# A change to a kernel

A Trainium2 kernel in raw Bass. Each change is traced through the code before it is run; then its result is given, and at the end why.

## The inputs

From the reference program:

~~~python
kernel_name = 'mk_xattn_seq_d2_seqx_r2_ca45b9'
~~~

The reference program's inputs, by name, type and shape:

~~~text
x: float32 [8, 512, 512]
ctx_1024: float32 [8, 512, 512]
L0_xattn_Wq: float32 [512, 512]
L0_xattn_Wk: float32 [512, 512]
L0_xattn_Wv: float32 [512, 512]
L1_xattn_gq: float32 [512]
L1_xattn_bq: float32 [512]
L1_xattn_gkv: float32 [512]
L1_xattn_bkv: float32 [512]
L1_xattn_Wq: float32 [512, 512]
L1_xattn_Wkv: float32 [512, 1024]
L1_xattn_Wproj: float32 [512, 512]
L1_xattn_bproj: float32 [512]
L1_xattn_gm: float32 [512]
L1_xattn_bm: float32 [512]
L1_xattn_W1: float32 [512, 2048]
L1_xattn_b1: float32 [2048]
L1_xattn_W2: float32 [2048, 512]
L1_xattn_b2: float32 [512]
~~~

## The kernel

This version passes the check below. Parts that the changes do not touch are left out, as marked.

~~~python
import numpy as np
import concourse.bass as bass
from concourse import mybir
F32 = mybir.dt.float32
F32R = mybir.dt.float32r
ACT = mybir.ActivationFunctionType
ALU = mybir.AluOpType
AX = mybir.AxisListType
P = 128
T = 512
D = 512
F = 2048
B = 8
NH = 16
DK = D // NH
FC = D // P
TC = T // P
HC = F // P
G = P // DK
SCALE = float(DK) ** -0.5
EPS = 1e-5
KQ = 3 * DK
KM = KQ + 1
VW = 2 * DK + 1
CH = NH * TC
NP = B + 1
STACK_DMAS = 4
PLACE_DMAS = 2
ROW_DMAS = TC
NCOLS = 6 * FC + HC
GQ, BQ, GKV, BKV, GM, BM = range(6)
SHIFT = 7
WEIGH = 9
POOL_CHUNK = 2
STACK_AHEAD = 5
PRE = 6
COST = {"a": 2.0, "tg": 2.0, "ht": 2.0}
def parts_of(kind):
    return 1 if kind in COST else 4
class Plan:
    def __init__(self):
        self.ticks = 0
        self.s_at, self.t_at, self.pv_at = {}, {}, {}
        self.fill = {}
        self.tick_of_s, self.tick_of_pv = {}, {}
        self.bursts, self.by_chunk = {}, {}
        self.units, self.no, self.starts, self.ends, self.hi_no = [], {}, {}, {}, {}
        self.his = 0
        self.build()
    def unit_number(self, u):
        if u not in self.no:
            self.no[u] = len(self.units)
            self.units.append(u)
            if u[0] in ("a", "k", "q", "v", "ht"):
                self.hi_no[u] = self.his
                self.his += 1
        return self.no[u]
    def spread(self, ticks, units, front=False, behind=False):
        todo = [(u, i, COST.get(u[0], 12.0) / parts_of(u[0])) for u in units for i in range(parts_of(u[0]))]
        places = [(t, p) for t in ticks for p in ((0,) if front else (2,) if behind else (0, 1, 2))]
        total, done, at = sum(x[2] for x in todo), 0.0, 0
        for u, i, cost in todo:
            self.unit_number(u)
            at = min(len(places) - 1, int((done + cost / 2) * len(places) / total))
            t, p = places[at]
            self.fill.setdefault((t, p), []).append((*u, i))
            if i == 0:
                self.starts[u] = t
            done += cost
            if i == parts_of(u[0]) - 1:
                self.ends[u] = (t, p)
    def core(self, first, last, tick):
        for s in range(first, last):
            at = tick + s - first
            self.s_at[at], self.t_at[at + SHIFT], self.pv_at[at + WEIGH] = s, s, s
            self.tick_of_s[s], self.tick_of_pv[s] = at, at + WEIGH
    def build(self):
        spread = self.spread
        for t, units in enumerate(([("a", 0, c) for c in range(FC)], [("a", 1, c) for c in range(FC)],
                                   [("k", 0, 0)], [("q", 0, 0)], [("v", 0, 0), ("v", 0, 1)],
                                   [("v", 0, 2), ("v", 0, 3)])):
            spread([t], units, front=True)
        t0 = PRE
        self.core(0, CH, t0)
        spread(range(t0, t0 + 9), [(kind, 0, g) for g in range(1, G) for kind in "kq"])
        def keys_values(b):
            units = []
            for c in range(4):
                units += [("k", b + 1, c), ("v", b + 1, c)]
                if b + 1 < B:
                    units.append(("a", 3 + b, c))
            return units
# ... lines 93 to 116 left out
        def second(n, group):
            return [("y2", n, 4 * group + t) for t in range(TC)]
        def hidden(n, group):
            return [("hid", n, 4 * group + c) for c in range(4)]
        def burst(tick, n, group, units):
            self.bursts.setdefault(tick, []).append((n, group))
            spread([tick], units, front=True)
        def by_chunk(tick, n, group):
            self.by_chunk.setdefault(tick, []).append((n, group))
# ... lines 126 to 174 left out
    def end(self, *u):
        return self.ends[u][0]
PLAN = Plan()
NO = PLAN.no
TICKS = PLAN.ticks
def listed(pairs):
    out = {}
    for t, x in pairs:
        out.setdefault(t, []).append(x)
    return out
EVACUATED = {}
# ... lines 186 to 188 left out
NORMS = [("y", b) for b in range(B)] + [("x", b) for b in range(B)] + [("h", n) for n in range(1, NP)]
NORM_NO = {u: i for i, u in enumerate(NORMS)}
KQ_NO = {u: i for i, u in enumerate(u for u in PLAN.units if u[0] in ("k", "q"))}
V_NO = {u: i for i, u in enumerate(u for u in PLAN.units if u[0] == "v")}
GELUS = sorted([*PLAN.bursts.items(), *PLAN.by_chunk.items()])
GELU_NO = {u: i for i, u in enumerate(u for t, us in GELUS for u in us)}
G_HALVES = listed([(t + (1 + c if t < PLAN.base[NP] else 0), (n, group, c))
                   for t, us in GELUS for n, group in us for c in range(4)])
STAGED = [("y", b) for b in range(B)] + [("x", b) for b in range(1, B)]
STAGE_NO = {u: i for i, u in enumerate(STAGED)}
def transposed(kind, b):
    return ("a", 2 + b if kind == "y" else 10 + b, FC - 1)
def ready(*u):
    return NO[u] + 1
def emptied(*u):
    t, p = PLAN.ends[u]
    return t + (p == 2)
def norm_ticks(kind, i):
    if kind == "y" or i and kind == "x":
        at = PLAN.end("a", (2 if kind == "y" else 10) + i, 0) - 6
        if i == 0:
# ... lines 210 to 218 left out
def norm_tables():
    stats, deviations, scales = [], [], []
    for u in NORMS:
        a, b, c = norm_ticks(*u)
        stats += [(at, (*u, t)) for t, at in enumerate(a)]
        deviations.append((b, u))
        scales += [(at, (*u, t)) for t, at in enumerate(c)]
    return listed(stats), listed(deviations), listed(scales)
STATS, DEVIATIONS, SCALES = norm_tables()
def group_tick(n, g):
    return PLAN.tick_of_pv[n * CH + (g + 1) * G * TC - 1]
def is_last_group(n, g):
    return g == G - 1 and n in (0, NP - 1)
INVERTS, JOINS = [], []
for _n in range(NP):
# ... lines 234 to 244 left out
INVERTS, JOINS = listed(INVERTS), listed(JOINS)
WHOLE = ["wk", "wv", "wq"]
WHOLE_LOAD = {"wk": 0, "wv": PRE + 3, "wq": PRE + 11}
WHOLE_HI = listed([(PRE + 1, "wk"), (PRE + 5, "wv"), (PRE + 14, "wq")])
WHOLE_LO = listed([(PRE + 1 + c // 2, ("wk", c)) for c in range(FC)] + [(PRE + 5 + c // 2, ("wv", c))
                  for c in range(FC)] + [(PRE + 14 + c // 2, ("wq", c)) for c in range(FC)])
PIECES = 16
def piece_tick(i):
    return PRE + 19 + 5 * i if i < PIECES // 2 else PLAN.base[1] + 4 + 5 * (i - PIECES // 2)
PIECE_SPLIT = listed([(piece_tick(i), i) for i in range(PIECES)])
X_SUMS = listed([(norm_ticks("x", b)[0][0] - (4 if b > 2 else 3) + t if b > 1 else PLAN.gap + 3, (b, t)) for b in range(1, B) for t in range(TC)])
RES_SUMS = listed([(PLAN.base[n + 1] + (4 if n == 1 else 3) + t, (n, t)) for n in range(1, NP) for t in range(TC)])
BIAS_AT = PLAN.base[2] + 2
WO_AT = PLAN.base[1] + 48
# ... lines 259 to 262 left out
        at = PLAN.tick_of_s[h * TC]
        n, g = h // NH, h % NH // G
        stored = max(PLAN.end("k", n, g), PLAN.end("q", n, g)) + 1
        heads.append((max(at - STACK_AHEAD, stored), h))
        rows.append((at + TC, h))
        at = PLAN.tick_of_pv[h * TC + TC - 1]
        places.append((at + (4 if h % G == 0 else 1), h))
    for n in range(NP):
        for g in range(G):
            at = PLAN.tick_of_pv[n * CH + g * G * TC] - 12
            values.append((max(at, max(PLAN.end("v", n, c) for c in range(TC)) + 1), (n, g)))
    for u in PLAN.units:
        if u[0] in ("k", "q", "v"):
            stores.append((PLAN.end(*u) + 1, u))
    for kind, b in STAGED[2:]:
        i = STAGE_NO[kind, b]
        freed = PLAN.end(*transposed(*STAGED[i - 2])) + 1
        stage.append((max(freed, norm_ticks(kind, b)[0][0] - (4 if kind == "y" else 9)), (kind, b)))
    for n in range(1, NP):
        res.append((PLAN.base[n + 1] - (40 if n == 1 else 0), n))
        if n < NP - 1:
            outs.append((PLAN.end("y2", n, 15) + 1, (n, -1)))
        else:
            outs += [(PLAN.end("y2", n, 12 + t) + 1, (n, t)) for t in range(TC)]
    return [listed(x) for x in (heads, rows, places, values, stores, stage, res, outs)]
HEADS, ROWS, PLACES, VALUES, STORES, STAGE_LOADS, RES_LOADS, OUT_STORES = sync_tables()
W1_RING, W2_RING = 4, 6
W1_PIECES = [(n, c) for n in range(1, NP) for c in range(HC)]
def freed_by(kind, j):
    if kind == "w1":
        return ("hid", *W1_PIECES[j - W1_RING]) if j >= W1_RING else None
    if j < W2_RING:
        return None
    n, c = W1_PIECES[j - W2_RING]
    return ("y2", n, c // 4 * 4 + TC - 1)
def weight_tables():
    early, late = [], []
    for j, (n, c) in enumerate(W1_PIECES):
        for kind in ("w1", "w2"):
            u = freed_by(kind, j)
            freed = PLAN.end(*u) + 1 if u else 0
            if kind == "w1":
                at = PLAN.starts["hid", n, c] - 6
            else:
                at = PLAN.starts["y2", n, c // 4 * 4] - 12 + 2 * (c % 4)
            at = max(freed, at)
            if at < PLAN.base[NP]:
                early.append((at, (kind, j)))
            else:
                late.append((NO[u], PLAN.end(*u), (kind, j)))
    return listed(early), listed([(at, x) for _, at, x in sorted(late)])
W_LOADS, LATE_W_LOADS = weight_tables()
def by_vector(j):
    h, c = divmod(j, TC)
    return (TC - 1) * h + (c if c >= POOL_CHUNK else c + 1)
def xattn_program(nc, x, ctx, l0wq, l0wk, l0wv, wq, wk, wv, wo, w1, w2, cols, bproj, b2, ident, out):
    def scratch(name, shape):
        return nc.dram_tensor(name, shape, F32, kind="Internal").ap()
    kd = scratch("k_scratch", (NP, D, 2, T))
    qd = scratch("q_scratch", (NP, D, 2, T))
    vd = scratch("v_scratch", (NP, G, P, TC, G * VW))
    w1d = scratch("w1_scratch", (HC, P, FC * 2 * P))
    w2d = scratch("w2_scratch", (HC, P, 2 * D))
    place = [-(-nc.sbuf_base // 64) * 64]
    def sb(name, shape, dt, at=None):
        size = 4 * int(np.prod(shape[1:]))
        if at is None:
            at = place[0]
            place[0] += -(-size // 64) * 64
        return nc.alloc_sbuf_tensor_at(name, shape, dt, offset=at)
    q_st = sb("q_st", [P, G, T], F32R)
    k_st = sb("k_st", [P, G, T], F32R)
    v_s = sb("v_s", [P, 2, TC, G, VW], F32R)
    p_at = place[0]
    p_hi = sb("p_hi", [P, TC, T], F32R)
    p_lo = sb("p_lo", [P, TC, T], F32R)
    o_ab = sb("o_ab", [P, 2, T], F32)
    o_a, o_b = o_ab[:, 0], o_ab[:, 1]
    rs = sb("rs", [P, T], F32)
    rs_t = sb("rs_t", [P, T], F32)
    o_raw = sb("o_raw", [P, 2, T], F32)
    p_full = sb("p_full", [P, T], F32)
    b2_s = sb("b2_s", [P, D], F32)
    bp_s = sb("bp_s", [P, D], F32)
    id_s = sb("id_s", [P, P], F32)
    col_s = sb("col_s", [P, NCOLS], F32)
    negmax = sb("negmax", [P, 2, 32], F32R)
    negmax_t = sb("negmax_t", [P, 2, 32], F32)
    rinv = sb("rinv", [P, T // DK], F32)
    stats = sb("stats", [P, TC, 6], F32)
    mv = sb("mv", [P, 2, TC, 2], F32)
    var_e = sb("var_e", [P, TC], F32)
    rstd = sb("rstd", [P, 2, TC], F32)
    m_mean = sb("m_mean", [P, TC], F32)
    shift = sb("shift", [P, 2, TC], F32)
    m_half = sb("m_half", [P, TC], F32)
    eps_s = sb("eps_s", [P, TC], F32)
    tgt2_at = place[0]
    tgt2 = sb("tgt2", [P, TC, D], F32)
    wo_at = place[0]
    wo_s = sb("wo_s", [P, 2, FC, D], F32R)
    oT_at = place[0]
    oT = sb("oT", [P, 2, FC, T], F32R)
    xres_at = place[0]
    xres_a = sb("xres_a", [P, TC, D], F32)
    xres_b_at = place[0]
    xres_b = sb("xres_b", [P, TC, D], F32)
    place[0] = xres_b_at + 4 * 2 * NH * VW
    ht_at = place[0]
    ht = sb("ht", [P, TC, D], F32)
    hT_at = place[0]
    hT = sb("hT", [P, 2, FC, T], F32R)
    g_at = place[0]
    g_s = sb("g_s", [P, 2, 2, 4, T], F32R)
    h_at = place[0]
    h_st = sb("h_st", [P, 4, T], F32)
    w2_at = place[0]
    w2_r = sb("w2_r", [P, W2_RING, 2, D], F32R)
    w1_at = place[0]
    w1_r = sb("w1_r", [P, W1_RING, FC, 2, P], F32R)
    assert place[0] <= nc.sbuf_usable_end, (place[0], nc.sbuf_usable_end)
    xres = [xres_a, xres_b]
    l0wk_s = sb("l0wk_s", [P, 2, FC, D], F32R, at=wo_at)
    l0wv_s = sb("l0wv_s", [P, 2, FC, D], F32R, at=oT_at)
    l0wq_s = sb("l0wq_s", [P, 2, FC, D], F32R, at=hT_at)
    wq_s = sb("wq_s", [P, 2, FC, D], F32R, at=hT_at)
    wk_s = sb("wk_s", [P, 2, FC, D], F32R, at=w1_at)
    wv_s = sb("wv_s", [P, 2, FC, D], F32R, at=h_at + 4 * 2 * TC * D)
    l0wk_raw = sb("l0wk_raw", [P, FC, D], F32, at=tgt2_at)
    l0wq_raw = sb("l0wq_raw", [P, FC, D], F32, at=p_at)
    l0wv_raw = sb("l0wv_raw", [P, FC, D], F32, at=p_at + 4 * TC * T)
    whole_raw = sb("whole_raw", [P, FC, D], F32, at=tgt2_at)
    w1_raw = sb("w1_raw", [P, 2, 2, D], F32, at=tgt2_at)
    w2_raw = sb("w2_raw", [P, 2, 2, D], F32, at=ht_at)
# ... lines 397 to 404 left out
    def col(k, c):
        return col_s[:, FC * k + c:FC * k + c + 1]
    ps_s = nc.alloc_psum_tensor("ps_s", [P, 2, T], F32)
    ps_t = nc.alloc_psum_tensor("ps_t", [P, 2, T], F32)
    ps_o = nc.alloc_psum_tensor("ps_o", [P, T], F32)
    ps_d = nc.alloc_psum_tensor("ps_d", [P, 3, T], F32)
    def bank(u):
        return ps_d[:, NO[u] % 3]
# ... lines 413 to 444 left out
    p_exp = sem("p_exp")
    p_split = sem("p_split")
    p_pool_split = sem("p_pool_split")
    pv_done = sem("pv_done")
    o_moved = sem("o_moved")
# ... lines 450 to 472 left out
    def rows(dram, b):
        return dram[b].rearrange("(c p) d -> p c d", p=P)
    def staged_src(kind, b):
        return rows(ctx if kind == "y" else x, b)
    whole_dram = {"wk": wk, "wv": wv, "wq": wq}
    whole_s = {"wk": wk_s, "wv": wv_s, "wq": wq_s}
    def piece_view(i, a):
        if i < PIECES // 2:
            return piece_out[:, i % 2].rearrange("p c (k a j) -> p c k a j", k=FC, a=2)[:, :, :, a]
        return piece_out[:, i % 2].rearrange("p c (a j) -> p c a j", a=2)[:, :, a]
    def piece_in(i):
        if i < PIECES // 2:
            return w1_raw[:, i % 2].rearrange("p c (k j) -> p c k j", k=FC)
        return w2_raw[:, i % 2]
    def source(kind, i):
        if kind == "h":
            return xres[i % 2]
        return xt0 if (kind, i) == ("x", 0) else stage[:, STAGE_NO[kind, i] % 2]
# ... lines 491 to 493 left out
    def _(sp):
        def load_stack(h):
            n, g, k = h // NH, h % NH // G, h % G
            own = slice(h % NH * DK, h % NH * DK + DK)
            if h >= G:
                sp.wait_ge(t_ready, (h - G) * TC + TC)
            if k == 0:
                for u in (("k", n, g), ("q", n, g)):
                    i = KQ_NO[u]
                    sp.wait_ge(kq_stored[i % 2], 16 * (i // 2 + 1))
            k_hi = kd[n, own, 0].unsqueeze(1).broadcast_to([DK, 2, T])
            for dst, src in ((q_st[0:2 * DK, k], qd[n, own]), (k_st[0:2 * DK, k], k_hi),
                             (q_st[2 * DK:KQ, k], qd[n, own, 0]), (k_st[2 * DK:KQ, k], kd[n, own, 1])):
                sp.dma_start(dst.bitcast(F32), src).then_inc(stack_loaded[k], 16)
        def load_row(h):
            sp.wait_ge(max_turned, h + 1)
            for c in range(TC):
                sp.dma_start(q_st[KQ:KM, h % G, c * P:c * P + P].bitcast(F32),
                             negmax_t[c:P:32, h % 2]).then_inc(row_loaded[h % 2], 16)
        def place_head(h):
            j, done = h % G, h // G
            q = slice(j * DK, j * DK + DK)
            sp.wait_ge(o_moved, h + 1)
            if done:
                sp.wait_ge(o_joined, done)
            if h == 0:
                sp.wait_ge(consts_set, 4)
            sp.dma_start(o_ab[q], o_raw[0:2 * DK, h % 2]).then_inc(o_placed[j], 16)
            sp.dma_start(rs[q.start:q.start + 1], o_raw[2 * DK:VW, h % 2]).then_inc(o_placed[j], 16)
        def load_values(n, g):
            i = n * G + g
            if i >= 2:
                sp.wait_ge(pv_done, (i - 1) * G * TC)
            if g == 0:
                for c in range(TC):
                    j = V_NO["v", n, c]
                    sp.wait_ge(v_stored[j % 2], 16 * (j // 2 + 1))
            sp.dma_start(v_s[:, i % 2].rearrange("p c h e -> p c (h e)").bitcast(F32),
                         vd[n, g]).then_inc(v_loaded[i % 2], 16)
        def store(kind, n, i):
            sp.wait_ge(evacuated, ready(kind, n, i))
            if kind == "v":
                j = V_NO[kind, n, i]
                sp.dma_start(vd[n, :, :, i].rearrange("g p e -> p g e"),
                             v_out[:, j % 2].rearrange("p (g h) e -> p g (h e)", g=G).bitcast(F32))\
                    .then_inc(v_stored[j % 2], 16)
            else:
                j = KQ_NO[kind, n, i]
                sp.dma_start((kd if kind == "k" else qd)[n, i * P:i * P + P],
                             kq_out[:, j % 2].bitcast(F32)).then_inc(kq_stored[j % 2], 16)
        def load_stage(kind, b):
            i = STAGE_NO[kind, b]
            if i >= 2:
                sp.wait_ge(unit_ready, ready(*transposed(*STAGED[i - 2])))
            sp.dma_start(stage[:, i % 2], staged_src(kind, b)).then_inc(stage_loaded[i % 2], 16)
        def load_whole(name):
            i = WHOLE.index(name)
            if i == 0:
                sp.wait_ge(l0_split, 1)
            else:
                sp.wait_ge(whole_split, i)
            sp.dma_start(whole_raw[:], whole_dram[name]).then_inc(whole_loaded, 16)
        def load_piece(i):
            if i < 2:
                sp.wait_ge(whole_split, len(WHOLE))
            elif i in (PIECES // 2, PIECES // 2 + 1):
                sp.wait_ge(unit_ready, ready("a", 10, FC - 1))
            else:
                sp.wait_ge(piece_split, i - 1)
            src = w1 if i < PIECES // 2 else w2
            c = 2 * (i % (PIECES // 2))
            sp.dma_start((w1_raw if i < PIECES // 2 else w2_raw)[:, i % 2], src[c:c + 2].rearrange("c p e -> p c e"))\
                .then_inc(piece_loaded[i % 2], 16)
        def store_piece(i):
            sp.wait_ge(piece_split, i + 1)
            dst = w1d if i < PIECES // 2 else w2d
            c = 2 * (i % (PIECES // 2))
            sp.dma_start(dst[c:c + 2].rearrange("c p e -> p c e"), piece_out[:, i % 2].bitcast(F32))\
                .then_inc(piece_stored[i % 2], 16)
        def load_weight(kind, j):
            sp.wait_ge(unit_ready, ready(*freed_by(kind, j)))
            c = j % HC
            if kind == "w1":
                sp.dma_start(w1_r[:, j % W1_RING].rearrange("p k a j -> p (k a j)").bitcast(F32), w1d[c])\
                    .then_inc(w1_loaded[j % W1_RING], 16)
            else:
                sp.dma_start(w2_r[:, j % W2_RING].rearrange("p a j -> p (a j)").bitcast(F32), w2d[c])\
                    .then_inc(w2_loaded[j % W2_RING], 16)
        def load_residual(n):
            if n >= 3:
                sp.wait_ge(out_stored[n % 2], 16 * ((n - 1) // 2))
            elif n == 1:
                for s in range(2):
                    sp.wait_ge(v_stored[s], 16 * (NP * TC // 2))
            else:
                for s in range(2):
                    sp.wait_ge(kq_stored[s], 16 * (NP * G))
            sp.dma_start(xres[n % 2][:], rows(x, n - 1)).then_inc(res_loaded[n % 2], 16)
        def store_out(n, t):
            if t < 0:
                sp.wait_ge(evacuated, ready("y2", n, 15))
                sp.dma_start(rows(out, n - 1), xres[n % 2][:]).then_inc(out_stored[n % 2], 16)
            else:
                sp.wait_ge(evacuated, ready("y2", n, 12 + t))
                sp.dma_start(rows(out, n - 1)[:, t], xres[n % 2][:, t]).then_inc(out_stored[n % 2], 16)
# ... lines 599 to 643 left out
    def _(pe):
        def transposes(u, src):
            for t in range(TC):
                ins = nc.tensor.transpose(bank(u)[:, t * P:t * P + P], src(t), id_s[:])
            ins.then_inc(unit_ready, 1)
        def part(kind, n, c, i):
            u = (kind, n, c)
            if i == 0 and NO[u] >= 3:
                pe.wait_ge(evacuated, NO[u] - 2)
            if kind == "a":
                if n in (1, 10):
# ... lines 655 to 657 left out
                if c == 0:
                    if n == 0:
                        pe.wait_ge(stage_loaded[0], 16)
                    elif n == 1:
                        pe.wait_ge(x0_loaded, 16)
                    else:
                        pe.wait_ge(normed, NORM_NO["y" if n < 10 else "x", (n - 2) % B] + 1)
                transposes(u, lambda t: src[:, t, c * P:c * P + P])
                return
            if kind == "tg":
                pe.wait_ge(o_joined, c + 1)
                transposes(u, lambda t: o_l0[:, c, t * P:t * P + P])
                return
            if kind == "ht":
                if c == 0:
                    pe.wait_ge(normed, NORM_NO["h", n] + 1)
                transposes(u, lambda t: ht[:, t, c * P:c * P + P])
                return
            if kind in ("k", "q", "v"):
                act = (1 if kind == "q" else 0) if n == 0 else (9 if kind == "q" else 1) + n
                if c == 0:
                    pe.wait_ge(evacuated, ready("a", act, i))
                src = aT[:, act % 2]
                if n == 0:
                    w = {"k": l0wk_s, "q": l0wq_s, "v": l0wv_s}[kind]
                    if i == 0 and c == 0:
                        pe.wait_ge(l0_split, {"k": 1, "q": 2, "v": 3}[kind])
                else:
                    w = {"k": wk_s, "q": wq_s, "v": wv_s}[kind]
                    if n == 1 and i == 0 and c == 0:
                        pe.wait_ge(whole_split, {"k": 1, "v": 2, "q": 3}[kind])
                if kind == "v":
                    lhs, rhs = [src[:, a, i, c * P:c * P + P] for a in range(2)], [w[:, b, i] for b in range(2)]
                else:
                    lhs, rhs = [w[:, a, i, c * P:c * P + P] for a in range(2)], [src[:, b, i] for b in range(2)]
            elif kind == "out":
                if c == 0:
                    pe.wait_ge(o_joined, n * G + i + 1)
                    if n == 1:
                        pe.wait_ge(wo_split, i + 1)
                lhs, rhs = [oT[:, a, i, c * P:c * P + P] for a in range(2)], [wo_s[:, b, i] for b in range(2)]
            elif kind == "hid":
                j = (n - 1) * HC + c
                if i == 0:
                    pe.wait_ge(w1_loaded[j % W1_RING], 16 * (j // W1_RING + 1))
                if c == 0:
                    pe.wait_ge(evacuated, ready("ht", n, i))
                lhs, rhs = [w1_r[:, j % W1_RING, i, a] for a in range(2)], [hT[:, b, i] for b in range(2)]
            else:
                group, t = divmod(c, TC)
                done = GELU_NO[n, group]
                j = (n - 1) * HC + 4 * group + i
                if t == 0:
                    pe.wait_ge(g_lo, 4 * done + i + 1)
                    pe.wait_ge(w2_loaded[j % W2_RING], 16 * (j // W2_RING + 1))
                lhs = [g_s[:, done % 2, a, i, t * P:t * P + P] for a in range(2)]
                rhs = [w2_r[:, j % W2_RING, b] for b in range(2)]
            for m, (a, b) in enumerate(((0, 0), (0, 1), (1, 0))):
                ins = nc.tensor.matmul(bank(u), lhs[a], rhs[b], start=(i == 0 and m == 0), stop=(i == 3 and m == 2))
            if i == 3:
                ins.then_inc(unit_ready, 1)
        def fill(tick, at):
            for kind, n, c, i in PLAN.fill.get((tick, at), []):
                part(kind, n, c, i)
        pe.wait_ge(ident_loaded, 16)
        for tick in range(TICKS):
            s = PLAN.s_at.get(tick)
            if s is not None:
                h, c = divmod(s, TC)
                if c == 0:
                    pe.wait_ge(stack_loaded[h % G], 16 * STACK_DMAS * (h // G + 1))
                if s >= 2:
                    pe.wait_ge(s_maxed, s - 1)
                nc.tensor.matmul(ps_s[:, c % 2], q_st[0:KQ, h % G, c * P:c * P + P], k_st[0:KQ, h % G],
                                 start=True, stop=True).then_inc(s_ready, 1)
            fill(tick, 0)
            s = PLAN.t_at.get(tick)
            if s is not None:
                h, c = divmod(s, TC)
                if c == 0:
                    pe.wait_ge(row_loaded[h % 2], 16 * ROW_DMAS * (h // 2 + 1))
                    if h == 0:
                        pe.wait_ge(consts_set, 1)
                if s >= 2:
                    if (s - 2) % TC == POOL_CHUNK:
                        pe.wait_ge(p_exp, s - 1)
                    else:
                        pe.wait_ge(p_split, by_vector(s - 2))
                nc.tensor.matmul(ps_t[:, c % 2], k_st[0:KM, h % G, c * P:c * P + P], q_st[0:KM, h % G],
                                 start=True, stop=True).then_inc(t_ready, 1)
            fill(tick, 1)
            s = PLAN.pv_at.get(tick)
            if s is not None:
                h, c = divmod(s, TC)
                group = h // G
                if c == 0:
                    if h:
                        pe.wait_ge(o_moved, h)
                    if h % G == 0:
                        pe.wait_ge(v_loaded[group % 2], 16 * (group // 2 + 1))
                if c == POOL_CHUNK:
                    pe.wait_ge(p_pool_split, h + 1)
                else:
                    pe.wait_ge(p_split, by_vector(s))
                for m, src in enumerate((p_hi, p_lo)):
                    ins = nc.tensor.matmul(ps_o[0:VW], v_s[:, group % 2, c, h % G], src[:, c],
                                           start=(c == 0 and m == 0), stop=(c == TC - 1 and m == 1))
                ins.then_inc(pv_done, 1)
            fill(tick, 2)
    @block.scalar
    def _(act):
        def plain(u, dst, src):
            act.wait_ge(unit_ready, NO[u] + 1)
            act.activation(dst, src, ACT.Identity).then_inc(hi_ready, 1)
        def affine(u, dst, gain, bias, c):
            act.wait_ge(unit_ready, NO[u] + 1)
            act.activation(dst, bank(u), ACT.Identity, bias=col(bias, c), scale=col(gain, c))
            act.activation(bank(u), bank(u), ACT.Identity, bias=col(bias, c), scale=col(gain, c))\
                .then_inc(hi_ready, 1)
        def evacuate(kind, n, c):
            u = (kind, n, c)
            if kind == "a":
                dst = aT[:, n % 2, 0, c]
                if n < 2:
                    plain(u, dst, bank(u))
                else:
                    if n == 2 and c == 0:
                        act.wait_ge(const_loaded, 48)
                    affine(u, dst, *((GKV, BKV) if n < 10 else (GQ, BQ)), c)
            elif kind == "ht":
                affine(u, hT[:, 0, c], GM, BM, c)
            elif kind in ("k", "q"):
                j = KQ_NO[u]
                if j >= 2:
                    act.wait_ge(kq_stored[j % 2], 16 * (j // 2))
                plain(u, kq_out[:, j % 2, 0], bank(u))
            elif kind == "v":
                j = V_NO[u]
                if j >= 2:
                    act.wait_ge(v_stored[j % 2], 16 * (j // 2))
                plain(u, v_out[:, j % 2, :, 0:2 * DK:2], bank(u).rearrange("p (h d) -> p h d", h=NH))
        def load_weight(kind, j):
            u = freed_by(kind, j)
            if u:
                act.wait_ge(unit_ready, ready(*u))
            elif kind == "w1" and j == 0:
                act.wait_ge(unit_ready, ready("k", NP - 1, G - 1))
                for r in range(2):
                    act.wait_ge(piece_stored[r], 16 * (PIECES // 2))
            elif kind == "w2" and j == 0:
                act.wait_ge(unit_ready, ready("a", 9 + B, FC - 1))
            c = j % HC
            if kind == "w1":
                act.dma_start(w1_r[:, j % W1_RING].rearrange("p k a j -> p (k a j)").bitcast(F32), w1d[c])\
                    .then_inc(w1_loaded[j % W1_RING], 16)
            else:
                act.dma_start(w2_r[:, j % W2_RING].rearrange("p a j -> p (a j)").bitcast(F32), w2d[c])\
                    .then_inc(w2_loaded[j % W2_RING], 16)
        def scaled(kind, i, t):
            no = NORM_NO[kind, i]
            if t == 0:
                act.wait_ge(ln_shift, no + 1)
                if (kind, i) == ("y", 0):
                    act.wait_ge(unit_ready, ready("a", 0, FC - 1))
                elif kind == "h" and i == 1:
                    act.wait_ge(wo_split, FC)
                elif kind == "h":
                    act.wait_ge(unit_ready, ready("ht", i - 1, FC - 1))
            src, dst = (xres[i % 2], ht) if kind == "h" else (source(kind, i),) * 2
            ins = act.activation(dst[:, t], src[:, t], ACT.Identity, bias=shift[:, no % 2, t:t + 1],
                                 scale=rstd[:, no % 2, t:t + 1])
            if t == TC - 1:
                ins.then_inc(normed, 1)
        def l0_weights(name, dst, raw):
            act.wait_ge(l0_loaded[name], 16)
            act.activation(dst[:, 0], raw[:], ACT.Identity).then_inc(l0_hi, 1)
        for tick in range(TICKS):
            for u in EVACUATED.get((tick, False), []):
                evacuate(*u)
            for n, group in PLAN.bursts.get(tick, []):
                done = GELU_NO[n, group]
                act.wait_ge(evacuated, ready("hid", n, 4 * group + 3))
                act.activation(h_st[:], h_st[:], ACT.Gelu).then_inc(gelu_done, 4)
            s = PLAN.t_at.get(tick)
            if s is not None:
                c = s % TC
                act.wait_ge(t_ready, s + 1)
                if s >= TC:
                    act.wait_ge(pv_done, s + 1 - TC)
                if s == 0:
                    act.wait_ge(l0_split, 3)
                act.activation(p_hi[:, c], ps_t[:, c % 2], ACT.Exp, scale=SCALE)
                whole = ps_t[:, c % 2]
                if c == POOL_CHUNK:
                    whole = p_full[:]
                    if s >= TC:
                        act.wait_ge(p_pool_split, s // TC)
                act.activation(whole, ps_t[:, c % 2], ACT.Exp, scale=SCALE).then_inc(p_exp, 1)
            for u in EVACUATED.get((tick, True), []):
                evacuate(*u)
            for n, group, c in G_HALVES.get(tick, []):
                done = GELU_NO[n, group]
                if (n, group) in PLAN.by_chunk.get(tick, []):
                    act.wait_ge(evacuated, ready("hid", n, 4 * group + c))
                    act.activation(h_st[:, c], h_st[:, c], ACT.Gelu).then_inc(gelu_done, 1)
                act.wait_ge(gelu_done, 4 * done + c + 1)
                act.activation(g_s[:, done % 2, 0, c], h_st[:, c], ACT.Identity).then_inc(g_hi, 1)
            s = PLAN.pv_at.get(tick)
            if s is not None and s % TC == TC - 1:
                h = s // TC
                act.wait_ge(pv_done, s + 1)
                if h >= 2:
                    act.wait_ge(o_placed[(h - 2) % G], ((h - 2) // G + 1) * (16 * PLACE_DMAS))
                act.activation(o_raw[0:VW, h % 2], ps_o[0:VW], ACT.Identity).then_inc(o_moved, 1)
            for kind, j in W_LOADS.get(tick, []):
                load_weight(kind, j)
            for kind, i, t in SCALES.get(tick, []):
                scaled(kind, i, t)
            if tick == 0:
                l0_weights("l0wk", l0wk_s, l0wk_raw)
            if tick == 1:
                l0_weights("l0wq", l0wq_s, l0wq_raw)
            if tick == 2:
                l0_weights("l0wv", l0wv_s, l0wv_raw)
            for name in WHOLE_HI.get(tick, []):
                if name == "wq":
                    act.wait_ge(unit_ready, ready("q", 0, G - 1))
                act.wait_ge(whole_loaded, 16 * (WHOLE.index(name) + 1))
                act.activation(whole_s[name][:, 0], whole_raw[:], ACT.Identity).then_inc(whole_hi, 1)
    @block.vector
    def _(dve):
        def low(u, dst, hi, view=lambda b: b):
            dve.wait_ge(hi_ready, PLAN.hi_no[u] + 1)
            dve.tensor_tensor(dst, view(bank(u)), hi.bitcast(F32), ALU.subtract).then_inc(evacuated, 1)
        def evacuate(kind, n, c):
            u = (kind, n, c)
            if kind == "a":
                low(u, aT[:, n % 2, 1, c], aT[:, n % 2, 0, c])
            elif kind == "ht":
                low(u, hT[:, 1, c], hT[:, 0, c])
            elif kind in ("k", "q"):
                j = KQ_NO[u] % 2
                low(u, kq_out[:, j, 1], kq_out[:, j, 0])
            elif kind == "v":
                j = V_NO[u] % 2
                low(u, v_out[:, j, :, 1:2 * DK:2], v_out[:, j, :, 0:2 * DK:2],
                    lambda b: b.rearrange("p (h d) -> p h d", h=NH))
            elif kind == "tg":
                dve.wait_ge(unit_ready, NO[u] + 1)
                if c == 0:
                    dve.wait_ge(piece_split, PIECES // 2)
                added, own = bank(u).rearrange("p (t d) -> p t d", t=TC), slice(c * P, c * P + P)
                dve.tensor_copy(tgt2[:, :, own], added)
                dve.tensor_tensor(xt0[:, :, own], xt0[:, :, own], added, ALU.add).then_inc(evacuated, 1)
            elif kind == "out":
                if c == 0:
                    dve.wait_ge(res_summed, n)
                dve.wait_ge(unit_ready, NO[u] + 1)
                dve.tensor_tensor(xres[n % 2][:, c], bank(u), xres[n % 2][:, c], ALU.add).then_inc(evacuated, 1)
            elif kind == "hid":
                done = GELU_NO[n, c // 4]
                if done:
                    dve.wait_ge(g_lo, 4 * done - 3 + c % 4)
                dve.wait_ge(unit_ready, NO[u] + 1)
                dve.tensor_scalar(h_st[:, c % 4], bank(u), col_s[:, 6 * FC + c:6 * FC + c + 1], None,
                                  ALU.add).then_inc(evacuated, 1)
            else:
                if c < TC:
                    dve.wait_ge(b2_summed, n)
                dve.wait_ge(unit_ready, NO[u] + 1)
                t = c % TC
                dve.tensor_tensor(xres[n % 2][:, t], bank(u), xres[n % 2][:, t], ALU.add).then_inc(evacuated, 1)
# ... lines 930 to 938 left out
                else:
                    dve.wait_ge(evacuated, ready("tg", 0, G - 1))
            dve.bn_stats(stats[:, t], src[:, t])
            if t < TC - 1:
                return
            dve.drain()
            if no >= 2:
                dve.wait_ge(ln_shift, no - 1)
            for r in range(TC):
                ins = dve.bn_aggr(mv[:, no % 2, r], stats[:, r])
            ins.then_inc(ln_var, 1)
        def invert(n, g, step):
            done = n * G + g
            if step == 0:
                for j in range(G):
                    dve.wait_ge(o_placed[j], (done + 1) * (16 * PLACE_DMAS))
                dve.transpose(rs_t[:], rs[:]).then_inc(inv_own, 1)
            elif step == 1:
                dve.wait_ge(inv_own, done * 2 + 1)
                sums = rs_t[:].rearrange("p (b e) -> p b e", e=DK)[:, :, 0]
                dve.reciprocal(rinv[:], sums).then_inc(inv_own, 1)
            elif step == 2:
                dve.wait_ge(inv_own, done * 2 + 2)
                dve.tensor_copy(rs_t[:].rearrange("p (b e) -> p b e", e=DK),
                                rinv[:].unsqueeze(2).broadcast_to([P, T // DK, DK])).then_inc(inv_copied, 1)
            else:
                dve.wait_ge(inv_copied, done + 1)
                dve.transpose(rs[:], rs_t[:]).then_inc(inv_ready, 1)
        def l0_weights(name, order, dst, raw):
            dve.wait_ge(l0_hi, order)
            dve.tensor_tensor(dst[:, 1], raw[:], dst[:, 0].bitcast(F32), ALU.subtract).then_inc(l0_split, 1)
        dve.memset(k_st[KQ:KM].bitcast(F32), 1.0).then_inc(consts_set, 1)
        dve.memset(rs[:], 1.0).then_inc(consts_set, 1)
        dve.memset(rs_t[:], 1.0).then_inc(consts_set, 1)
        dve.memset(v_out[:, :, :, 2 * DK:VW].bitcast(F32), 1.0).then_inc(consts_set, 1)
        dve.memset(negmax[:].bitcast(F32), 0.0)
        dve.drain()
        for tick in range(TICKS):
            s = PLAN.s_at.get(tick)
            if s is not None:
                h, c = divmod(s, TC)
                dve.wait_ge(s_ready, s + 1)
                dve.tensor_reduce(negmax[:, h % 2, c:c + 1], ps_s[:, c % 2], AX.X, ALU.max,
                                  negate=True).then_inc(s_maxed, 1)
                if c == TC - 1:
                    dve.wait_ge(s_maxed, s + 1)
                    if h >= 2:
                        dve.wait_ge(row_loaded[h % 2], 16 * ROW_DMAS * (h // 2))
                    dve.transpose(negmax_t[:, h % 2], negmax[:, h % 2].bitcast(F32)).then_inc(max_turned, 1)
            for u in EVACUATED.get((tick, False), []):
                evacuate(*u)
            s = PLAN.t_at.get(tick)
            if s is not None and s % TC != POOL_CHUNK:
                c = s % TC
                dve.wait_ge(p_exp, s + 1)
                dve.tensor_tensor(p_lo[:, c], ps_t[:, c % 2], p_hi[:, c].bitcast(F32),
                                  ALU.subtract).then_inc(p_split, 1)
            for u in EVACUATED.get((tick, True), []):
                evacuate(*u)
            for n, g, step in INVERTS.get(tick, []):
                invert(n, g, step)
            if tick == 0:
                l0_weights("l0wk", 1, l0wk_s, l0wk_raw)
            if tick == 1:
                l0_weights("l0wq", 2, l0wq_s, l0wq_raw)
            if tick == 3:
                l0_weights("l0wv", 3, l0wv_s, l0wv_raw)
            for kind, i, t in STATS.get(tick, []):
                statistics(kind, i, t)
    @block.gpsimd
    def _(pool):
        def whole_low(name, c):
            if c == 0:
                pool.wait_ge(whole_hi, WHOLE.index(name) + 1)
            w = whole_s[name]
            ins = pool.tensor_tensor(w[:, 1, c], whole_raw[:, c], w[:, 0, c].bitcast(F32), ALU.subtract)
            if c == FC - 1:
                ins.then_inc(whole_split, 1)
        def piece(i):
            if i == 0:
                pool.wait_ge(unit_ready, ready("k", 0, G - 1))
            if i >= 2:
                pool.wait_ge(piece_stored[i % 2], 16 * (i // 2))
            pool.wait_ge(piece_loaded[i % 2], 16 * (i // 2 + 1))
            pool.tensor_copy(piece_view(i, 0), piece_in(i)).then_inc(piece_hi, 1)
            pool.wait_ge(piece_hi, i + 1)
            pool.tensor_tensor(piece_view(i, 1), piece_in(i), piece_view(i, 0).bitcast(F32), ALU.subtract)\
                .then_inc(piece_split, 1)
        def split_wo(c):
            if c == 0:
                pool.wait_ge(wo_loaded, 16)
                for r in range(2):
                    pool.wait_ge(piece_stored[r], 16 * (PIECES // 2))
            pool.tensor_copy(wo_s[:, 0, c], wo_raw[:, c]).then_inc(wo_hi, 1)
            pool.wait_ge(wo_hi, c + 1)
            pool.tensor_tensor(wo_s[:, 1, c], wo_raw[:, c], wo_s[:, 0, c].bitcast(F32), ALU.subtract)\
                .then_inc(wo_split, 1)
        def inverse_deviation(kind, i):
            no = NORM_NO[kind, i]
            pool.wait_ge(ln_var, no + 1)
            if no >= 2:
                pool.wait_ge(normed, no - 1)
            if no:
                pool.wait_ge(ln_shift, no)
            pool.tensor_tensor(var_e[:], mv[:, no % 2, :, 1], eps_s[:], ALU.add).then_inc(ln_eps, 1)
            pool.tensor_scalar(m_mean[:], mv[:, no % 2, :, 0], -1.0, None, ALU.mult).then_inc(ln_minus, 1)
            pool.wait_ge(ln_eps, no + 1)
            pool.tensor_tensor(rstd[:, no % 2], var_e[:], m_half[:], ALU.pow).then_inc(ln_rstd, 1)
            pool.wait_ge(ln_minus, no + 1)
            pool.wait_ge(ln_rstd, no + 1)
            pool.tensor_tensor(shift[:, no % 2], m_mean[:], rstd[:, no % 2], ALU.mult).then_inc(ln_shift, 1)
        def join(n, g, step):
            done = n * G + g
            if step == 0:
                for j in range(G):
                    pool.wait_ge(o_placed[j], (done + 1) * (16 * PLACE_DMAS))
                pool.tensor_tensor(o_a, o_a, o_b, ALU.add).then_inc(join_own, 1)
            elif step == 1:
                pool.wait_ge(join_own, done * 3 + 1)
                pool.wait_ge(inv_ready, done + 1)
                if n == 0:
                    if g == 0:
                        pool.wait_ge(unit_ready, ready("v", 0, TC - 1))
                    pool.tensor_tensor(o_l0[:, g], o_a, rs[:], ALU.mult).then_inc(o_joined, 1)
                    pool.sem_inc(join_own, 2)
                    return
                if g == 0:
                    pool.wait_ge(unit_ready, ready("tg", 0, G - 1) if n == 1 else ready("out", n - 1, TC - 1))
                pool.tensor_tensor(oT[:, 0, g], o_a, rs[:], ALU.mult).then_inc(join_own, 1)
            elif step == 2 and n:
                pool.tensor_tensor(o_a, o_a, rs[:], ALU.mult).then_inc(join_own, 1)
            elif step == 3 and n:
                pool.wait_ge(join_own, done * 3 + 3)
                pool.tensor_tensor(oT[:, 1, g], o_a, oT[:, 0, g].bitcast(F32), ALU.subtract).then_inc(o_joined, 1)
        pool.memset(m_half[:], -0.5).then_inc(half_set, 1)
        pool.memset(eps_s[:], EPS).then_inc(half_set, 1)
        pool.wait_ge(half_set, 2)
        for tick in range(TICKS):
            s = PLAN.t_at.get(tick)
            if s is not None and s % TC == POOL_CHUNK:
                if s == POOL_CHUNK:
                    pool.wait_ge(l0_split, 3)
                pool.wait_ge(p_exp, s + 1)
                pool.tensor_tensor(p_lo[:, POOL_CHUNK], p_full[:], p_hi[:, POOL_CHUNK].bitcast(F32),
                                   ALU.subtract).then_inc(p_pool_split, 1)
            for n, g, step in JOINS.get(tick, []):
                join(n, g, step)
            for kind, i in DEVIATIONS.get(tick, []):
                inverse_deviation(kind, i)
            for n, group, c in G_HALVES.get(tick, []):
                done = GELU_NO[n, group]
                pool.wait_ge(g_hi, 4 * done + c + 1)
                pool.tensor_tensor(g_s[:, done % 2, 1, c], h_st[:, c], g_s[:, done % 2, 0, c].bitcast(F32),
                                   ALU.subtract).then_inc(g_lo, 1)
            for name, c in WHOLE_LO.get(tick, []):
                whole_low(name, c)
            for i in PIECE_SPLIT.get(tick, []):
                piece(i)
            for b, t in X_SUMS.get(tick, []):
                i = STAGE_NO["x", b]
                buf = stage[:, i % 2]
                if t == 0:
                    pool.wait_ge(stage_loaded[i % 2], 16 * (i // 2 + 1))
                    if b == 1:
                        pool.wait_ge(evacuated, ready("tg", 0, G - 1))
                ins = pool.tensor_tensor(buf[:, t], buf[:, t], tgt2[:, t], ALU.add)
                if t == TC - 1:
                    ins.then_inc(x_summed, 1)
            if BIAS_AT <= tick < BIAS_AT + TC:
                t = tick - BIAS_AT
                if t == 0:
                    pool.wait_ge(const_loaded, 48)
                pool.tensor_tensor(tgt2[:, t], tgt2[:, t], bp_s[:], ALU.add).then_inc(bias_added, 1)
            for n, t in RES_SUMS.get(tick, []):
                if t == 0:
                    pool.wait_ge(res_loaded[n % 2], 16 * ((n + 1) // 2))
                    pool.wait_ge(bias_added, TC if n > 1 else 1)
                elif n == 1:
                    pool.wait_ge(bias_added, t + 1)
                ins = pool.tensor_tensor(xres[n % 2][:, t], xres[n % 2][:, t], tgt2[:, t], ALU.add)
                if t == TC - 1:
                    ins.then_inc(res_summed, 1)
            for n in B2_SUMS.get(tick, []):
                pool.wait_ge(normed, NORM_NO["h", n] + 1)
                pool.tensor_tensor(xres[n % 2][:], xres[n % 2][:], b2_s[:].unsqueeze(1).broadcast_to([P, TC, D]),
                                   ALU.add).then_inc(b2_summed, 1)
            for c in range(FC):
                if tick == WO_AT + 2 * c:
                    split_wo(c)
    block_cm.__exit__(None, None, None)
def kernel(x, ctx_1024, L0_xattn_Wq, L0_xattn_Wk, L0_xattn_Wv, L1_xattn_gq, L1_xattn_bq, L1_xattn_gkv,
           L1_xattn_bkv, L1_xattn_Wq, L1_xattn_Wkv, L1_xattn_Wproj, L1_xattn_bproj, L1_xattn_gm,
           L1_xattn_bm, L1_xattn_W1, L1_xattn_b1, L1_xattn_W2, L1_xattn_b2):
    import concourse.bacc as bacc
    from concourse.bass_utils import run_bass_kernel_spmd
    def chunked(w):
        w = np.asarray(w)
        return np.ascontiguousarray(w.reshape(-1, P, w.shape[1]).transpose(1, 0, 2))
    def columns(v):
        return np.asarray(v).reshape(-1, P).T
# ... lines 1139 to 1160 left out
    args = [nc.dram_tensor(name, a.shape, mybir.dt.from_np(a.dtype), kind="ExternalInput").ap()
            for name, a in arrays.items()]
    out = nc.dram_tensor("out", (B, T, D), F32, kind="ExternalOutput").ap()
# ... lines 1164 to 1167 left out
~~~

## The check

Each version is built for the chip and then run in the instruction-level simulator with its race detector on. The run must end, and the outputs must be finite and agree with the reference within bounds. A version can fail by a data race, a semaphore race, a deadlock, NaN or inf, wrong values, a read of memory that it has not written, or a refusal by the build. The simulator fills memory that was never written with NaN and refuses most reads of bytes that still belong to an earlier tile.

## Change 1, to the kernel above

~~~diff
--- before.py
+++ after.py
@@ -31,7 +31,7 @@
 GQ, BQ, GKV, BKV, GM, BM = range(6)
 SHIFT = 7
 WEIGH = 9
-POOL_CHUNK = 2
+POOL_CHUNKS = (0, 2)
 STACK_AHEAD = 5
 PRE = 6
 COST = {"a": 2.0, "tg": 2.0, "ht": 2.0}
@@ -312,9 +312,11 @@
                 late.append((NO[u], PLAN.end(*u), (kind, j)))
     return listed(early), listed([(at, x) for _, at, x in sorted(late)])
 W_LOADS, LATE_W_LOADS = weight_tables()
+def by_gpsimd(j):
+    h, c = divmod(j, TC)
+    return len(POOL_CHUNKS) * h + sum(x <= c for x in POOL_CHUNKS)
 def by_vector(j):
-    h, c = divmod(j, TC)
-    return (TC - 1) * h + (c if c >= POOL_CHUNK else c + 1)
+    return j + 1 - by_gpsimd(j)
 def xattn_program(nc, x, ctx, l0wq, l0wk, l0wv, wq, wk, wv, wo, w1, w2, cols, bproj, b2, ident, out):
     def scratch(name, shape):
         return nc.dram_tensor(name, shape, F32, kind="Internal").ap()
@@ -341,7 +343,7 @@
     rs = sb("rs", [P, T], F32)
     rs_t = sb("rs_t", [P, T], F32)
     o_raw = sb("o_raw", [P, 2, T], F32)
-    p_full = sb("p_full", [P, T], F32)
+    p_full = sb("p_full", [P, 2, T], F32)
     b2_s = sb("b2_s", [P, D], F32)
     bp_s = sb("bp_s", [P, D], F32)
     id_s = sb("id_s", [P, P], F32)
@@ -739,7 +741,7 @@
                     if h == 0:
                         pe.wait_ge(consts_set, 1)
                 if s >= 2:
-                    if (s - 2) % TC == POOL_CHUNK:
+                    if (s - 2) % TC in POOL_CHUNKS:
                         pe.wait_ge(p_exp, s - 1)
                     else:
                         pe.wait_ge(p_split, by_vector(s - 2))
@@ -755,8 +757,8 @@
                         pe.wait_ge(o_moved, h)
                     if h % G == 0:
                         pe.wait_ge(v_loaded[group % 2], 16 * (group // 2 + 1))
-                if c == POOL_CHUNK:
-                    pe.wait_ge(p_pool_split, h + 1)
+                if c in POOL_CHUNKS:
+                    pe.wait_ge(p_pool_split, by_gpsimd(s))
                 else:
                     pe.wait_ge(p_split, by_vector(s))
                 for m, src in enumerate((p_hi, p_lo)):
@@ -848,10 +850,11 @@
                     act.wait_ge(l0_split, 3)
                 act.activation(p_hi[:, c], ps_t[:, c % 2], ACT.Exp, scale=SCALE)
                 whole = ps_t[:, c % 2]
-                if c == POOL_CHUNK:
-                    whole = p_full[:]
-                    if s >= TC:
-                        act.wait_ge(p_pool_split, s // TC)
+                if c in POOL_CHUNKS:
+                    own = by_gpsimd(s) - 1
+                    whole = p_full[:, own % 2]
+                    if own >= 2:
+                        act.wait_ge(p_pool_split, own - 1)
                 act.activation(whole, ps_t[:, c % 2], ACT.Exp, scale=SCALE).then_inc(p_exp, 1)
             for u in EVACUATED.get((tick, True), []):
                 evacuate(*u)
@@ -988,7 +991,7 @@
             for u in EVACUATED.get((tick, False), []):
                 evacuate(*u)
             s = PLAN.t_at.get(tick)
-            if s is not None and s % TC != POOL_CHUNK:
+            if s is not None and s % TC not in POOL_CHUNKS:
                 c = s % TC
                 dve.wait_ge(p_exp, s + 1)
                 dve.tensor_tensor(p_lo[:, c], ps_t[:, c % 2], p_hi[:, c].bitcast(F32),
@@ -1075,12 +1078,12 @@
         pool.wait_ge(half_set, 2)
         for tick in range(TICKS):
             s = PLAN.t_at.get(tick)
-            if s is not None and s % TC == POOL_CHUNK:
-                if s == POOL_CHUNK:
+            if s is not None and s % TC in POOL_CHUNKS:
+                c = s % TC
+                if s == POOL_CHUNKS[0]:
                     pool.wait_ge(l0_split, 3)
                 pool.wait_ge(p_exp, s + 1)
-                pool.tensor_tensor(p_lo[:, POOL_CHUNK], p_full[:], p_hi[:, POOL_CHUNK].bitcast(F32),
-                                   ALU.subtract).then_inc(p_pool_split, 1)
+                pool.tensor_tensor(p_lo[:, c], p_full[:, (by_gpsimd(s) - 1) % 2], p_hi[:, c].bitcast(F32), ALU.subtract).then_inc(p_pool_split, 1)
             for n, g, step in JOINS.get(tick, []):
                 join(n, g, step)
             for kind, i in DEVIATIONS.get(tick, []):
~~~

### Trace

1. The diff, hunk by hunk.
   - `POOL_CHUNK = 2` becomes `POOL_CHUNKS = (0, 2)`.
   - `by_gpsimd` is new, and `by_vector` becomes `j + 1 - by_gpsimd(j)`. Both are counts for `p_pool_split` and `p_split`.
   - `p_full` grows from [P, 512] to [P, 2, 512] fp32 in SBUF.
   - PE, t stage: the reuse wait for a `ps_t` bank is chosen by `in POOL_CHUNKS`.
   - PE, pv stage: the wait is `p_pool_split` at `by_gpsimd(s)` or `p_split` at `by_vector(s)`.
   - ACT: the second Exp of chunks 0 and 2 goes to `p_full[:, own % 2]`, with a wait on `p_pool_split` at `own - 1`.
   - DVE: chunk 0 is no longer subtracted there.
   - GpSimd: it subtracts chunks 0 and 2, and its `l0_split` wait moves to s = 0.

2. Counts. Each head has TC = 4 chunks. `by_gpsimd` gives 2h+1, 2h+1, 2h+2, 2h+2 for c = 0..3. For c = 1, `by_vector` is 4h+2-(2h+1) = 2h+1; for c = 3 it is 4h+4-(2h+2) = 2h+2.
   - DVE increments `p_split` once at c = 1 and once at c = 3, so after s = 1 it is 1, after s = 3 it is 2, after s = 5 it is 3.
   - GpSimd makes `p_pool_split` 1 after s = 0, 2 after s = 2, 3 after s = 4.
   - For the last head of a core with H heads, s = 4H-2 gives 2H and s = 4H-1 gives 2H. Every count names exactly the producer's own increment, and each semaphore has one incrementing engine.

3. Is a slot of `p_full` overwritten before GpSimd has read it? Chunk 0 has own = 2h, slot 0; chunk 2 has own = 2h+1, slot 1. At s = 4 own is 2, and ACT waits `p_pool_split` at 1, the subtraction of s = 0, the last reader of slot 0. At s = 6 own is 3 and the wait is 2, the subtraction of s = 2 in slot 1. At head 10, chunk 0, own is 20 and the wait is 19, which is own 18, the same slot. At s = 0 and s = 2 no earlier reader exists. The write is closed by `act.wait_ge(p_pool_split, own - 1)`.

4. Does GpSimd read written bytes? It waits `p_exp` at s+1. That increment sits on ACT's second Exp, which writes `p_full[:, own % 2]`, and the reader uses the same expression `(by_gpsimd(s) - 1) % 2`. The Trainium skill's PSUM page states that ScalarE's queue is strict FIFO, but issue order alone is not the point: `p_hi[:, c]` comes from the ACT instruction just before the incrementing one. Only consecutive ACT completions are relied on, the form chunk 2 already had. All three operands are [P, 512] in SBUF, so the ban on GpSimd touching PSUM is kept; `p_full[:, k]` has unit step.

5. Bank reuse of `ps_t`. Chunks 0 and 2 both use bank 0, chunks 1 and 3 bank 1. At s = 2 PE waits `p_exp` at 1: both Exps of s = 0 have read bank 0. At s = 4 it waits `p_exp` at 3. Could DVE still be reading bank 0? DVE skips s % 4 in (0, 2), so it no longer touches bank 0, and ACT writes nothing there, since `whole` is `p_full`. At s = 3 PE waits `p_split` at `by_vector(1)` = 1, and at s = 5 at `by_vector(3)` = 2, which cover DVE's reads of bank 1. No bank conflict follows.

6. `p_lo[:, 0]` has a new writer. Its previous reader is the pv matmul of s-4. ACT at s waits `pv_done` at s+1-TC before the Exps, and GpSimd waits `p_exp` at s+1, so the order reaches GpSimd. The next reader, pv of s, waits `p_pool_split` at `by_gpsimd(s)`: 1 for s = 0, 3 for s = 4. The overwrite of `p_hi[:, 0]` at s+4 follows `pv_done` of s, itself after GpSimd's subtraction.

7. `p_lo` starts at p_at + 8192, the bytes of `l0wv_raw`. DVE reads those for the third `l0_split`. GpSimd's first `p_lo` write is now s = 0, and `POOL_CHUNKS[0]` is 0, so the wait on 3 stands before it; ACT waits for the same value at s = 0.

8. DVE lost a wait on `p_exp` at chunk 0. Does another DVE access lean on it? The `negmax` transpose waits `row_loaded`, the inversions wait `o_placed` and their own counters, and evacuations wait `hi_ready` or `unit_ready`. None takes its order from chunk 0. Part of `statistics` is left out and cannot be read.

9. Deadlock. PE at pv of chunk 0 (two ticks after its t) now needs GpSimd through that t tick. Can GpSimd stand in front of it on something PE does later? Its queue waits on ACT, DVE or SP events of its own or earlier ticks. `whole_low("wq")` at PRE+14 needs ACT's `whole_hi` at PRE+14, which needs `("q", 0, 3)`, spread by PRE+8; the PV of s = 8 is at PRE+17. Pieces need `piece_loaded`, and `g_lo` work needs `g_hi` of the same tick. ACT's new wait at s = 4 (count 1) is already implied by `pv_done` at 1. The `JOINS` ticks lie in left-out lines; join waits on `o_placed`, whose source is an earlier pv. No cycle is visible.

10. Space. `sb` sizes up to `eps_s` were: q_st and k_st 16384, v_s 8320, p_hi and p_lo 16384, o_ab 4096, rs and rs_t 4096, o_raw 4096, p_full 2048, b2_s and bp_s 4096, id_s 512, the small ones 1344. That is 61376. Then tgt2 8192, wo_s 16384, oT 16384, xres_a 8192, xres_b 8320, ht 8192, hT 16384, g_s 32768, h_st 8192, w2_r 24576, w1_r 16384 bring 225344. Now it is 227392, against 229376 of active bytes per partition in the Trainium skill's SBUF page: 1984 remain. The old total already exceeds 208 KiB, so the full descriptor scratch is not deducted here. `nc.sbuf_base` and `nc.sbuf_usable_end` are set in lines not printed, so a refusal cannot be derived. The overlays printed use relative addresses and none covers `p_full`.

11. Weighing. Counts, slots, banks and overlays all close. The riskiest new access is ACT's write of `p_full[:, own % 2]`, closed by the wait at `own - 1`. The remaining doubt is the 1984-byte margin before base and reserve. The forecast is a pass, with a build refusal as the main alternative.

Verdict before the run: it passes the check (chance of passing: 77 in 100).

### Result

The version passed the check. It also gave the right result on a Trainium2 chip.

## Why change 1 passed

A near version failed with a data race:

~~~text
RaceCondition: Single-core race (core 0)
WRITE(p_full_58) without proper synchronization with prior op READ(p_full_58) which is Pool instruction #20, but this WRITE is only synchronized with Pool instructions through #15.
Prior Instruction I-22139 :  PL TensorTensor wait:S[p_exp]>=1 out=[dt.float32r@p_lo_53_set:[[2048, 128], [1, 512]]] in=[dt.float32@p_full_58_set:[[512, 128], [1, 512]], dt.float32@p_hi_52_set:[[2048, 128], [1, 512]]] op=AluOpType.subtract  update:S[p_pool_split]++1
[cut]
~~~

From that version to this one:

~~~diff
--- before.py
+++ after.py
@@ -344,5 +344,5 @@
     rs_t = sb("rs_t", [P, T], F32)
     o_raw = sb("o_raw", [P, 2, T], F32)
-    p_full = sb("p_full", [P, T], F32)
+    p_full = sb("p_full", [P, 2, T], F32)
     b2_s = sb("b2_s", [P, D], F32)
     bp_s = sb("bp_s", [P, D], F32)
@@ -852,7 +852,8 @@
                 whole = ps_t[:, c % 2]
                 if c in POOL_CHUNKS:
-                    whole = p_full[:]
-                    if s >= TC:
-                        act.wait_ge(p_pool_split, by_gpsimd(s) - 1)
+                    own = by_gpsimd(s) - 1
+                    whole = p_full[:, own % 2]
+                    if own >= 2:
+                        act.wait_ge(p_pool_split, own - 1)
                 act.activation(whole, ps_t[:, c % 2], ACT.Exp, scale=SCALE).then_inc(p_exp, 1)
             for u in EVACUATED.get((tick, True), []):
@@ -1083,5 +1084,5 @@
                     pool.wait_ge(l0_split, 3)
                 pool.wait_ge(p_exp, s + 1)
-                pool.tensor_tensor(p_lo[:, c], p_full[:], p_hi[:, c].bitcast(F32), ALU.subtract).then_inc(p_pool_split, 1)
+                pool.tensor_tensor(p_lo[:, c], p_full[:, (by_gpsimd(s) - 1) % 2], p_hi[:, c].bitcast(F32), ALU.subtract).then_inc(p_pool_split, 1)
             for n, g, step in JOINS.get(tick, []):
                 join(n, g, step)
~~~

Chunks 0 and 2 of one head now both pass through `p_full`, so a buffer with one slot would be rewritten within a head, and in the first head before any `pv_done` wait exists. The place most easily broken is s = 2 of the first head.

The near version had one slot and guarded it with `if s >= TC`. At s = 2 that test is false, so ACT's second Exp overwrote `p_full` with nothing ordering it after GpSimd's subtraction for s = 0. The message fits: the prior reader is the Pool TensorTensor I-22139 with `wait:S[p_exp]>=1`, which is s = 0, reading `p_full_58`. The message names the write only by buffer, but in the printed code the only later ACT write of `p_full` without a wait on `p_pool_split` is the one at s = 2. From s = 4 on, that version's wait on `by_gpsimd(s) - 1` covered the previous subtraction.

Here s = 0 has own 0, slot 0, and s = 2 has own 1, slot 1, so the first two writes have no earlier reader. At s = 4 own is 2 and `act.wait_ge(p_pool_split, own - 1)` waits for 1, the subtraction that read slot 0. At s = 6 the wait is 2, for slot 1.

The rule comes from the code and the message: a write must be ordered after another engine's last read of the same bytes. The original kernel used the buffer once per head, so its first reuse was at s = 6, where `s >= TC` held.

The trace in hindsight. Step 3 decided it: its slots and waits recount correctly (own 2 waits 1, own 3 waits 2, own 20 waits 19). Step 9 is false in "Its queue waits on ACT, DVE or SP events": GpSimd also waits on PE, as in `pool.wait_ge(unit_ready, ready("k", 0, G - 1))` and in `join`. Its conclusion of no cycle stands, since the run ended. Steps 8, 9 and 10 leaned in part on left-out lines (`statistics`, the `JOINS` ticks, the SBUF base and end). The result settles the space doubt of step 10, where 227392 and 1984 recount correctly, and the deadlock doubt. The chip gave the right result as well; no chip run of the near version is shown.

To carry over. When a second chunk per iteration is routed through a shared buffer, recheck the guard that skips the first reuse wait: count uses of each slot, not loop iterations, and confirm that the wait names that slot's last reader.
